# A change to a kernel

A Trainium2 kernel in raw Bass. Each change is traced through the code before it is run; then its result is given, and at the end why.

## The inputs

From the reference program:

~~~python
kernel_name = 'mk_adaln_d1_jaxref_r4_6be65d'
~~~

The reference program's inputs, by name, type and shape:

~~~text
L0_attn_x: float32 [2, 2048, 256]
L0_attn_Wq: float32 [256, 256]
L0_attn_Wk: float32 [256, 256]
L0_attn_Wv: float32 [256, 256]
L0_attn_Wo: float32 [256, 256]
L0_ffn_w1s: float32 [256, 1024]
L0_ffn_w2s: float32 [256, 1024]
L0_ffn_w3s: float32 [1024, 256]
L0_ffn_W1: float32 [8, 256, 1024]
L0_ffn_W2: float32 [8, 256, 1024]
L0_ffn_W3: float32 [8, 1024, 256]
L0_ffn_Wg: float32 [256, 8]
L0_c: float32 [2, 256]
L0_wmod: float32 [256, 1536]
~~~

## The kernel

This version passes the check below. Parts that the changes do not touch are left out, as marked.

~~~python
import concourse.bass as bass
from concourse import mybir
from contextlib import ExitStack
# ... lines 4 to 10 stand in the diff
ACT = mybir.ActivationFunctionType
AX = mybir.AxisListType
ds = bass.ds
P = 128
B, S, D = 2, 2048, 256
T = B * S
KD = D // P
H, HD = 16, 16
F = 1024
KF = F // P
E = 8
CHUNKS = T // P
TILE = 256
SUB = TILE // P
STEPS = T // TILE
TILES_MAX = T // TILE + E
# ... lines 27 to 34 stand in the diff
    def __init__(self, eng, sem, passed=0):
        self.eng, self.sem, self.passed, self.n = eng, sem, passed, 0
    def __call__(self, ins):
        ins.then_inc(self.sem, 1)
        self.n += 1
    def wait(self):
        self.eng.wait_ge(self.sem, self.passed + self.n)
    def step(self, ins):
        self(ins)
        self.wait()
class Tensors:
    def __init__(self, nc, stack):
        self.nc, self.stack = nc, stack
    def sb(self, name, shape, dtype=F32):
        return self.stack.enter_context(self.nc.sbuf_tensor(name, shape, dtype))
    def ps(self, name, shape):
        return self.stack.enter_context(self.nc.psum_tensor(name, shape, F32))
    def sem(self, name):
        return self.stack.enter_context(self.nc.semaphore(name))
# ... lines 54 to 60 left out
        last = nc.gpsimd.tensor_tensor(y, y, t, ALU.mult)
# ... lines 62 to 66 left out
def setup(nc, g, dram):
    with ExitStack() as stack:
        t = Tensors(nc, stack)
        cond = t.sb("cond", [P, KD, B])
        cond_e = t.sb("cond_e", [P, KD, B])
        cond_silu = t.sb("cond_silu", [P, KD, B])
# ... lines 73 to 79 stand in the diff
        row_ps = t.ps("row_ps", [P, 2, 512])
# ... lines 81 to 88 stand in the diff
                sp.dma_start(cond[:], dram["c"].rearrange("(k p) b -> p k b", p=P)).then_inc(cond_in, 16)
                sp.dma_start(wmod[:], dram["wmod"].rearrange("(k p) n -> p k n", p=P)).then_inc(wmod_in, 16)
                for i, w in enumerate(("wq", "wk", "wv")):
                    sp.dma_start(wqkv[:, :, i * D:(i + 1) * D],
                                 dram[w].rearrange("(k p) n -> p k n", p=P)).then_inc(wq_in, 16)
                sp.dma_start(g.wo[:], dram["wo"].rearrange("(k p) n -> p k n", p=P)).then_inc(wo_in, 16)
# ... lines 95 to 104 stand in the diff
                        n = min(10, SORTED // P - a)
# ... lines 106 to 112 stand in the diff
                nc.gpsimd.memset(zeros[:], 0.0).then_inc(zeroed, 1)
                order(nc.gpsimd.memset(g.ident[:], 0.0))
                order(nc.gpsimd.memset(g.mask[:], 0.0))
# ... lines 116 to 122 left out
                    pattern=[[-1, P]], channel_multiplier=1))
                order(nc.gpsimd.tensor_copy(g.identb[:], g.ident[:]))
# ... lines 125 to 135 stand in the diff
                                out=prev, in_=prev, compare_op=ALU.is_gt, fill=MASKED, base=0,
# ... lines 137 to 140 left out
                order.wait()
            @block.scalar
            def _(act):
                act.wait_ge(cond_in, 16)
                nc.scalar.activation(cond_e[:], cond[:], ACT.Exp, scale=-1.0).then_inc(act_done, 1)
                act.wait_ge(wq_in, 48)
                nc.scalar.activation(g.wqkv_hi[:, :, 0:D], wqkv[:, :, 0:D], ACT.Copy,
                                     scale=HD ** -0.5).then_inc(act_done, 1)
                nc.scalar.activation(g.wqkv_hi[:, :, D:3 * D], wqkv[:, :, D:3 * D], ACT.Copy).then_inc(act_done, 1)
            @block.vector
            def _(dve):
# ... lines 152 to 156 left out
                nc.vector.tensor_copy(
                    cond_wide[:], cond_silu[:].unsqueeze(3).broadcast_to([P, KD, B, P])).then_inc(silu_done, 1)
# ... lines 159 to 169 left out
                dve.wait_ge(row_used, B)
                order.wait()
# ... lines 172 to 178 left out
                order(nc.vector.scalar_tensor_tensor(
                    g.wqkv_lo[:, :, 0:D], wqkv[:, :, 0:D], HD ** -0.5, g.wqkv_hi[:, :, 0:D].bitcast(F32),
# ... lines 181 to 187 stand in the diff
                pe.wait_ge(silu_done, 1)
# ... lines 189 to 203 left out
def project(nc, g, dram):
    with ExitStack() as stack:
        t = Tensors(nc, stack)
        xn = t.sb("xn", [P, 2, SUB, D])
        h_t = t.sb("h_t", [P, 2, KD, TILE])
# ... lines 209 to 216 stand in the diff
        minus_half_var = t.sb("minus_half_var", [P, 2, SUB])
        guess = t.sb("guess", [P, 2, SUB], I32)
        rstd = t.sb("rstd", [P, 2, SUB])
        newt = t.sb("newt", [P, 2, SUB])
        h_ps = t.ps("h_ps", [P, KD, TILE])
        qk_ps = t.ps("qk_ps", [P, 2, 2, 512])
        v_ps = t.ps("v_ps", [P, 2, SUB, D])
        x_in = [t.sem(f"x_in{u}") for u in range(2)]
# ... lines 225 to 231 stand in the diff
            with eng.Fori(0, STEPS // 2 - 2) as k:
# ... lines 233 to 239 left out
        with nc.Block() as block:
            @block.sync
            def _(sp):
# ... lines 243 to 250 left out
                def body(n, u, k, last):
                    if inside(last, 4):
                        sp.wait_ge(x_in[u], 16 * (k + 2))
                        load(n + 4, u, k)
# ... lines 255 to 261 stand in the diff
                for u in range(2):
                    sp.wait_ge(qk_out[u], 16 * (STEPS // 2 + 1))
                    sp.wait_ge(v_out[u], 16 * (STEPS // 2 + 1))
# ... lines 265 to 277 stand in the diff
                    rsqrt(nc, order, rstd[:, u], guess[:, u], minus_half_var[:, u], newt[:, u],
# ... lines 279 to 282 left out
                    per = find_rstd(m, m % 2, m * per)
# ... lines 284 to 299 stand in the diff
                def evacuate_h(m, u, batch):
                    act.wait_ge(s["h_transposed"], m + 1)
                    for kd in range(KD):
# ... lines 303 to 305 left out
                        last_ins = nc.scalar.activation(h_hi[:, u, kd], h_ps[:, kd], ACT.Identity, bias=sh, scale=sc)
                    last_ins.then_inc(s["hi_ready"], 1)
                evacuate_h(0, 0, 0)
                def body(n, u, k, last):
                    if inside(last, 1):
                        evacuate_h(n + 1, 1 - u, (n + 1) // (STEPS // B))
                    act.wait_ge(s["qk_done"], n + 1)
                    act.wait_ge(qk_out[u], 16 * (k + 1))
                    for half in range(2):
                        last_ins = nc.scalar.activation(
                            qk[:, u, 0, 2 * half:2 * half + 2].rearrange("p m t -> p (m t)"),
                            qk_ps[:, u, half], ACT.Copy)
# ... lines 318 to 327 stand in the diff
                def take_stats(m, u, k, passed):
                    order = OwnOrder(dve, s["dve_own"], passed)
# ... lines 330 to 333 left out
                    order.wait()
# ... lines 335 to 337 left out
                    order.wait()
# ... lines 339 to 344 left out
                def normalise(m, u):
                    dve.wait_ge(s["rstd_ready"], m + 1)
                    for c in range(SUB):
                        last_ins = nc.vector.tensor_scalar(
                            xn[:, u, c], g.x[:, ds(m * SUB + c, 1), :].rearrange("p a d -> p (a d)"),
                            mean_var[:, u, c, 0:1], rstd[:, u, c:c + 1], ALU.subtract, ALU.mult)
                    last_ins.then_inc(s["xn_ready"], 1)
                def rest_of_h(m, u):
                    dve.wait_ge(s["hi_ready"], m + 1)
                    nc.vector.tensor_tensor(h_lo[:, u], h_t[:, u], h_hi[:, u].bitcast(F32),
                                            ALU.subtract).then_inc(s["lo_ready"], 1)
# ... lines 356 to 361 left out
                def body(n, u, k, last):
                    if inside(last, 1):
                        rest_of_h(n + 1, 1 - u)
                    if inside(last, 2):
                        dve.wait_ge(s["h_transposed"], n + 1)
# ... lines 367 to 369 left out
                    dve.wait_ge(s["qk_hi"], n + 1)
                    for half in range(2):
                        last_ins = nc.vector.tensor_tensor(
# ... lines 373 to 385 stand in the diff
                def transpose_h(m, u):
                    pe.wait_ge(s["xn_ready"], m + 1)
                    for kd in range(KD):
                        for c in range(SUB):
                            last_ins = nc.tensor.transpose(h_ps[:, kd, c * P:(c + 1) * P],
                                                           xn[:, u, c, kd * P:(kd + 1) * P], g.ident[:])
                    last_ins.then_inc(s["h_transposed"], 1)
                transpose_h(0, 0)
                def body(n, u, k, last):
# ... lines 395 to 397 left out
                    pe.wait_ge(s["qk_split"], n + 1)
                    for m in range(4):
# ... lines 400 to 406 stand in the diff
                                            [(h_hi[:, u, kd, cols], h_lo[:, u, kd, cols],
                                              g.wqkv_hi[:, kd, 2 * D:3 * D], g.wqkv_lo[:, kd, 2 * D:3 * D])
                                             for kd in range(KD)], None)
                    last_ins.then_inc(s["v_done"], 1)
# ... lines 411 to 416 left out
        last = nc.tensor.matmul(out, l_hi, r_hi, start=False, stop=(i == n - 1))
# ... lines 418 to 420 left out
def attend(nc, g, dram):
    with ExitStack() as stack:
# ... lines 423 to 435 stand in the diff
        stats = t.sb("stats2", [P, 6])
        mean_var = t.sb("mean_var2", [P, 2])
# ... lines 438 to 442 left out
        xn = t.sb("xn2", [P, D])
# ... lines 444 to 457 stand in the diff
        s = {n: t.sem("a_" + n) for n in names}
        LOADS = 9
        def chunks(eng, body, epilogue=None):
            body(0, 0, 0, True, False)
            body(1, 1, 0, False, False)
            with eng.Fori(1, CHUNKS // 2 - 1) as k:
                for u in range(2):
                    body(2 * k + u, u, k, False, False)
            body(CHUNKS - 2, 0, CHUNKS // 2 - 1, False, False)
            body(CHUNKS - 1, 1, CHUNKS // 2 - 1, False, True)
            if epilogue:
                epilogue(CHUNKS, 0)
        with nc.Block() as block:
            @block.sync
            def _(sp):
# ... lines 473 to 481 left out
                def store_h(c, u):
                    sp.wait_ge(s["h_ready"], c)
                    sp.dma_start(dram["h_rows"][ds(c * P - P, P), :], h[:, 1 - u, :]).then_inc(h_out[1 - u], 16)
                load(0, 0)
                load(1, 1)
                def body(c, u, k, first, last):
                    if not first:
                        store_h(c, u)
                    if not isinstance(c, int) or c + 2 < CHUNKS:
                        sp.wait_ge(s["pv_done"], 8 * c + 8 + 2)
                        load(c + 2, u)
                chunks(sp, body, store_h)
                for u in range(2):
# ... lines 495 to 501 stand in the diff
                    pool.sem_inc(h_out[u], 16)
                OWN = 13
                def after(c, u):
                    order = OwnOrder(pool, s["pool_own"], (c - 1) * OWN)
# ... lines 506 to 512 left out
                    nc.gpsimd.tensor_tensor(
                        h[:, 1 - u], h_mul[:], g.shift_b[:, ds(batch, 1), :].rearrange("p a d -> p (a d)"),
                        ALU.add).then_inc(s["h_ready"], 1)
                    assert order.n == OWN
                chunks(pool, lambda c, u, k, first, last: None if first else after(c, u), after)
# ... lines 518 to 538 stand in the diff
                        n = 8 * c + p
                        if not (last and p == PAIRS - 1):
# ... lines 541 to 575 stand in the diff
                    x = g.x[:, ds(c - 1, 1), :].rearrange("p a d -> p (a d)")
                    nc.vector.tensor_tensor(gated[:], wo_ps[:, D:2 * D],
                                            g.gate_a[:, ds(batch, 1), :].rearrange("p a d -> p (a d)"),
# ... lines 579 to 584 stand in the diff
                    order.wait()
                    apart(nc, g)
                    order.step(nc.vector.bn_aggr(mean_var[:], stats[:]))
                    order(nc.vector.tensor_scalar(minus_half_var[:], mean_var[:, 1:2], EPS, -0.5, ALU.add, ALU.mult))
                    order.step(nc.vector.tensor_scalar(var[:], mean_var[:, 1:2], EPS, None, ALU.add))
                    nc.vector.tensor_scalar(guess[:], var[:].bitcast(I32), 1, -1, ALU.logical_shift_right,
                                            ALU.bitwise_xor).then_inc(s["guess_ready"], 1)
                def normalise(c):
                    dve.wait_ge(s["rstd_ready"], c)
                    x = g.x[:, ds(c - 1, 1), :].rearrange("p a d -> p (a d)")
                    nc.vector.tensor_scalar(xn[:], x, mean_var[:, 0:1], rstd[:, 0:1], ALU.subtract,
                                            ALU.mult).then_inc(s["xn_ready"], 1)
# ... lines 597 to 641 stand in the diff
                    last_ins.then_inc(s["scored"], 1)
                def transpose_probs(n, p):
                    pe.wait_ge(s["exp_done"], n + 1)
                    for i in range(2):
                        for w in range(2):
                            last_ins = nc.tensor.transpose(pt_ps[:, p % 2, (2 * i + w) * P:(2 * i + w + 1) * P],
# ... lines 648 to 669 stand in the diff
                        last_ins = nc.tensor.transpose(wo_ps[:, kd * P:(kd + 1) * P], a[:, kd * P:(kd + 1) * P], g.ident[:])
                    last_ins.then_inc(s["att_transposed"], 1)
                def project_att(c):
                    pe.wait_ge(s["att_t_ready"], c)
                    for kd in range(KD):
                        last_ins = nc.tensor.matmul(wo_ps[:, D:2 * D], att_t[:, kd], g.wo[:, kd],
                                                    start=(kd == 0), stop=(kd == KD - 1))
                    last_ins.then_inc(s["wo_done"], 1)
                def transpose_h(c, u):
# ... lines 679 to 695 stand in the diff
                        n = 8 * c + p
                        if p == 1 and not first:
                            transpose_att(c)
                        if p == 3 and not first:
# ... lines 700 to 709 stand in the diff
                        if p == 7 and not first:
                            route_h(c)
                def epilogue(c, u):
                    transpose_att(c)
                    project_att(c)
                    transpose_h(c, u)
                    route_h(c)
                chunks(pe, body, epilogue)
def route(nc, g, dram):
    with ExitStack() as stack:
# ... lines 720 to 725 left out
        sums = t.sb("count_sums", [P, 2, CHUNKS, E])
# ... lines 727 to 732 left out
        raw_in, hi_done, lo_done, eight_ready, chosen, ranked, own = (
            t.sem("r_" + n) for n in ("raw_in", "hi_done", "lo_done", "eight_ready", "chosen", "ranked", "own"))
        with nc.Block() as block:
# ... lines 736 to 740 left out
            def _(act):
                for i in range(3):
                    act.wait_ge(raw_in, 48)
                    cols = slice(i * KD * F, (i + 1) * KD * F)
                    nc.scalar.activation(g.w_hi[:, 0, cols], g.raw[:, cols], ACT.Copy).then_inc(hi_done, 1)
            @block.gpsimd
            def _(pool):
# ... lines 748 to 750 left out
                for i in range(3):
                    pool.wait_ge(hi_done, i + 1)
                    cols = slice(i * KD * F, (i + 1) * KD * F)
                    nc.gpsimd.tensor_tensor(g.w_lo[:, 0, cols], g.raw[:, cols], g.w_hi[:, 0, cols].bitcast(F32),
                                            ALU.subtract).then_inc(lo_done, 1)
                pool.wait_ge(lo_done, 3)
# ... lines 757 to 806 left out
            def _(pe):
# ... lines 808 to 810 left out
                nc.tensor.matmul(count_ps[:, 0:CHUNKS * E], g.ones[:], flat, start=True, stop=True).then_inc(ranked, 1)
# ... lines 812 to 818 left out
def experts(nc, g, dram):
    with ExitStack() as stack:
# ... lines 821 to 832 left out
        h_ps = t.ps("e_h_ps", [P, KD, TILE])
# ... lines 834 to 837 left out
        s = {n: t.sem("e_" + n) for n in names}
        def tiles(eng, body, before=None):
# ... lines 840 to 843 left out
            def expert(e, slot, more):
                first = eng.value_load(g.bounds[0:1, ds(e, 1)], min_val=STEPS, max_val=STEPS + TILES_MAX - 1)
# ... lines 846 to 860 left out
        with nc.Block() as block:
            @block.sync
            def _(sp):
# ... lines 864 to 866 left out
                def body(i, slot, nxt, routed, last):
                    snap = (lambda v: v) if isinstance(i, int) else (lambda v: sp.snap(sp.to_reg(v)))
# ... lines 869 to 921 left out
            def _(act):
# ... lines 923 to 925 left out
                def body(i, slot, nxt, routed, last):
# ... lines 927 to 937 left out
                    if routed:
                        act.wait_ge(s["y_done"], i + 1)
                        act.wait_ge(s["y_out"], 16 * i)
                        nc.scalar.activation(y[:], y_ps[:, :, 0:D], ACT.Copy).then_inc(s["y_used"], 1)
# ... lines 942 to 944 left out
            def _(dve):
                def rest_of_h(i):
                    dve.wait_ge(s["h_hi_ready"], i + 1)
                    nc.vector.tensor_tensor(h_lo[:], h_ps[:], h_hi[:].bitcast(F32), ALU.subtract).then_inc(s["h_ready"], 1)
                def body(i, slot, nxt, routed, last):
                    def low(j):
                        dve.wait_ge(s["a_hi_done"], KF * i + j + 1)
                        nc.vector.tensor_tensor(a_lo[:, j], a[:, j % 3], a_hi[:, j].bitcast(F32),
                                                ALU.subtract).then_inc(s["a_ready"], 1)
# ... lines 954 to 963 left out
                    if not routed:
# ... lines 965 to 972 left out
                        nc.vector.tensor_tensor(x, x, gated[:], ALU.add).then_inc(s["gated_ready"], 1)
# ... lines 974 to 976 left out
            def _(pe):
                def transpose_h(i):
# ... lines 979 to 983 left out
                    ins.then_inc(s["h_transposed"], 1)
# ... lines 985 to 1012 left out
def combine(nc, g, dram):
    with ExitStack() as stack:
# ... lines 1015 to 1018 left out
        out = [t.sem(f"c_out{u}") for u in range(2)]
        fetched = [t.sem(f"c_fetched{u}") for u in range(2)]
        index_ready, used, ready, own = (t.sem("c_" + n) for n in ("index_ready", "used", "ready", "own"))
        with nc.Block() as block:
            @block.gpsimd
            def _(pool):
                pool.sem_inc(used, 2)
                with pool.Fori(0, CHUNKS // 2) as k:
                    for u in range(2):
# ... lines 1028 to 1030 left out
                        nc.gpsimd.tensor_copy(index[:, u], g.slots[:, ds(c, 1)]).then_inc(index_ready, 1)
# ... lines 1032 to 1038 left out
            def _(dve):
                with dve.Fori(0, CHUNKS // 2) as k:
                    for u in range(2):
# ... lines 1042 to 1044 left out
                        nc.vector.tensor_tensor(gated[:, u], routed[:, u],
                                                flat(g.gate_b[:, ds(c // (CHUNKS // B), 1), :]), ALU.mult).then_inc(used, 1)
                        dve.wait_ge(used, c + 3)
                        x = flat(g.x[:, ds(c, 1), :])
                        nc.vector.tensor_tensor(x, x, gated[:, u], ALU.add).then_inc(ready, 1)
            @block.sync
            def _(sp):
                with sp.Fori(0, CHUNKS // 2) as k:
                    for u in range(2):
                        c = 2 * k + u
                        sp.wait_ge(ready, c + 1)
                        sp.dma_start(dram["out"][ds(c * P, P), :],
                                     g.x[:, ds(c, 1), :].rearrange("p a d -> p (a d)")).then_inc(out[u], 16)
                for u in range(2):
                    sp.wait_ge(out[u], 16 * (CHUNKS // 2))
class Globals:
    def __init__(self, t):
        self.x = t.sb("x_res", [P, CHUNKS, D])
        self.ident = t.sb("ident", [P, P])
        self.before = t.sb("before", [P, P])
        self.ones = t.sb("ones", [P, P])
        self.magic = t.sb("magic", [P, SUB], I32)
        self.three_halves = t.sb("three_halves", [P, SUB])
        self.logits = t.sb("logits", [P, CHUNKS, E])
        self.scrap = t.sb("scrap", [P, 5])
# ... lines 1070 to 1077 stand in the diff
        self.wg = t.sb("wg_sb", [P, KD, E])
        self.shift_a = t.sb("shift_a", [P, B, KD])
# ... lines 1080 to 1083 left out
    def for_experts(self, t):
        self.slots = t.sb("slots", [P, CHUNKS], U32)
        self.bounds = t.sb("bounds", [P, E + 1], I32)
        self.w_hi = t.sb("w_hi", [P, 2, 3 * KD * F], F32R)
# ... lines 1088 to 1094 stand in the diff
    with ExitStack() as stack:
        g = Globals(Tensors(nc, stack))
# ... lines 1097 to 1129 left out
~~~

## The check

Each version is built for the chip and then run in the instruction-level simulator with its race detector on. The run must end, and the outputs must be finite and agree with the reference within bounds. A version can fail by a data race, a semaphore race, a deadlock, NaN or inf, wrong values, a read of memory that it has not written, or a refusal by the build. The simulator fills memory that was never written with NaN and refuses most reads of bytes that still belong to an earlier tile.

## Change 1, to the kernel above

~~~diff
--- before.py
+++ after.py
@@ -4,7 +4,6 @@
 F32 = mybir.dt.float32
 F32R = mybir.dt.float32r
 BF16 = mybir.dt.bfloat16
-F16 = mybir.dt.float16
 I32 = mybir.dt.int32
 U32 = mybir.dt.uint32
 ALU = mybir.AluOpType
@@ -27,8 +26,7 @@
 SORTED = (TILES_MAX + 1) * TILE
 EPS = 1e-5
 MASKED = -1e30
-VROW = 50
-VCOLS = 3 * HD + 1
+VROW = HD + 1
 PAIRS = H // 2
 RSQRT_MAGIC = 0x5F3759DF + 1
 class OwnOrder:
@@ -73,7 +71,7 @@
         cond_wide = t.sb("cond_wide", [P, KD, B, P])
         wmod = t.sb("wmod", [P, KD, 6 * D])
         wqkv = t.sb("wqkv", [P, KD, 3 * D])
-        zeros = t.sb("zeros", [P, 10, D])
+        zeros = g.zeros
         sign = t.sb("gate_sign", [P, B, D])
         size = t.sb("gate_size", [P, B, D])
         col_ps = t.ps("col_ps", [P, 512])
@@ -81,8 +79,9 @@
         cond_in, wmod_in, wq_in, wo_in = (t.sem(n) for n in ("cond_in", "wmod_in", "wq_in", "wo_in"))
         act_done, col_done, row_done, row_used = (
             t.sem(n) for n in ("s_act_done", "s_col_done", "s_row_done", "s_row_used"))
-        silu_done, dve_own, pool_own, zeroed, zero_out = (
-            t.sem(n) for n in ("silu_done", "s_dve_own", "s_pool_own", "zeroed", "zero_out"))
+        silu_done, dve_own, pool_own, zeroed = (
+            t.sem(n) for n in ("silu_done", "s_dve_own", "s_pool_own", "zeroed"))
+        pad_out, zero_out = g.pad_out, g.zero_out
         with nc.Block() as block:
             @block.sync
             def _(sp):
@@ -95,10 +94,9 @@
                 sp.dma_start(g.wg[:], dram["wg"].rearrange("(k p) n -> p k n", p=P)).then_inc(wo_in, 16)
                 sp.wait_ge(zeroed, 1)
                 sp.dma_start(dram["qk"].rearrange("a f t -> (a f) t")[:, 0:P].rearrange("(m p) t -> p m t", p=P),
-                             zeros[:, 0:4, :].rearrange("p a (c t) -> p (a c) t", t=P)).then_inc(zero_out, 16)
+                             zeros[:, 0:4, :].rearrange("p a (c t) -> p (a c) t", t=P)).then_inc(pad_out, 16)
                 sp.dma_start(dram["v"][0:P, :],
-                             zeros[:, 0:2, :].rearrange("p a b -> p (a b)")[:, 0:H * VROW // 2].bitcast(BF16)
-                             ).then_inc(zero_out, 16)
+                             zeros[:, 0:2, :].rearrange("p a b -> p (a b)")[:, 0:H * VROW]).then_inc(pad_out, 16)
                 for name in ("h_sorted", "y_sorted"):
                     rows = dram[name].rearrange("(a p) d -> p a d", p=P)
                     for a in range(0, SORTED // P, 10):
@@ -106,7 +104,7 @@
                         sp.dma_start(rows[:, a:a + n, :], zeros[:, 0:n, :]).then_inc(zero_out, 16)
                 sp.wait_ge(cond_in, 16)
                 sp.wait_ge(wo_in, 32)
-                sp.wait_ge(zero_out, 16 * (2 + 2 * -(-SORTED // P // 10)))
+                sp.wait_ge(pad_out, 32)
             @block.gpsimd
             def _(pool):
                 order = OwnOrder(pool, pool_own)
@@ -125,11 +123,11 @@
                 order(nc.gpsimd.affine_select(
                     out=g.before[:], in_=g.before[:], compare_op=ALU.is_gt, fill=0.0, base=0,
                     pattern=[[1, P]], channel_multiplier=-1))
-                for m in range(16):
+                for m in range(2):
                     for head in range(2):
                         prev = g.mask[:, m, head * 256:head * 256 + P]
                         own = g.mask[:, m, head * 256 + P:head * 256 + 2 * P]
-                        if m % (S // TILE) == 0:
+                        if m == 0:
                             order(nc.gpsimd.memset(prev, MASKED))
                         else:
                             order(nc.gpsimd.affine_select(
@@ -181,7 +179,6 @@
                     ALU.mult, ALU.subtract))
                 order(nc.vector.tensor_tensor(g.wqkv_lo[:, :, D:3 * D], wqkv[:, :, D:3 * D],
                                               g.wqkv_hi[:, :, D:3 * D].bitcast(F32), ALU.subtract))
-                order(nc.vector.memset(g.v_ones[:], 1.0))
                 order.wait()
             @block.tensor
             def _(pe):
@@ -209,8 +206,7 @@
         h_hi = t.sb("h_hi", [P, 2, KD, TILE], F32R)
         h_lo = t.sb("h_lo", [P, 2, KD, TILE], F32R)
         qk = t.sb("qk_hilo", [P, 2, 2, 4, TILE], F32R)
-        v_rows = t.sb("v_rows", [P, 2, SUB, H, VROW], BF16)
-        v_rest = t.sb("v_rest", [P, 2, SUB, D])
+        v_rows = t.sb("v_rows", [P, 2, SUB, H, VROW])
         stats = t.sb("stats", [P, 2, SUB, 6])
         mean_var = t.sb("mean_var", [P, 2, SUB, 2])
         var = t.sb("var", [P, 2, SUB])
@@ -225,7 +221,7 @@
         qk_out = [t.sem(f"qk_out{u}") for u in range(2)]
         v_out = [t.sem(f"v_out{u}") for u in range(2)]
         names = ("guess_ready", "rstd_ready", "xn_ready", "h_transposed", "hi_ready", "lo_ready",
-                 "qk_done", "v_done", "qk_hi", "v_0", "v_1", "qk_split", "v_rest_ready", "v_split", "dve_own",
+                 "qk_done", "v_done", "qk_hi", "qk_split", "v_ready", "ones_ready", "dve_own",
                  "pool_own")
         s = {n: t.sem("p_" + n) for n in names}
         def steps(eng, body):
@@ -255,7 +251,7 @@
                     sp.wait_ge(s["qk_split"], n + 3)
                     sp.dma_start(dram["qk"].rearrange("a (m p) t -> p (a m) t", p=P)[:, :, ds(n * TILE + P, TILE)],
                                  qk[:, u].rearrange("p a m t -> p (a m) t").bitcast(F32)).then_inc(qk_out[u], 16)
-                    sp.wait_ge(s["v_split"], n + 3)
+                    sp.wait_ge(s["v_ready"], n + 3)
                     sp.dma_start(dram["v"][ds(n * TILE + P, TILE), :].rearrange("(s p) c -> p s c", p=P),
                                  v_rows[:, u].rearrange("p s h c -> p s (h c)")).then_inc(v_out[u], 16)
                 steps(sp, body)
@@ -265,13 +261,12 @@
             @block.gpsimd
             def _(pool):
                 pool.sem_inc(s["qk_split"], 2)
-                pool.sem_inc(s["v_rest_ready"], 2)
-                pool.sem_inc(s["v_split"], 2)
+                pool.sem_inc(s["v_ready"], 2)
                 for u in range(2):
                     pool.sem_inc(qk_out[u], 16)
                     pool.sem_inc(v_out[u], 16)
                 for u in range(2):
-                    nc.gpsimd.tensor_copy(v_rows[:, u, :, :, 3 * HD:VROW], g.v_ones[:])
+                    nc.gpsimd.memset(v_rows[:, u, :, :, HD:VROW], 1.0).then_inc(s["ones_ready"], 1)
                 def find_rstd(m, u, passed):
                     order = OwnOrder(pool, s["pool_own"], passed)
                     pool.wait_ge(s["guess_ready"], m + 1)
@@ -284,16 +279,6 @@
                 def body(n, u, k, last):
                     if inside(last, 3):
                         find_rstd(n + 3, 1 - u, (n + 3) * per)
-                    pool.wait_ge(s["v_rest_ready"], n + 3)
-                    nc.gpsimd.tensor_tensor(g.scrap[:, 2:3], g.scrap[:, 1:2], g.scrap[:, 1:2], ALU.add)
-                    rest = v_rest[:, u].rearrange("p s (h d) -> p s h d", h=H)
-                    nc.gpsimd.tensor_copy(v_rows[:, u, :, :, HD:2 * HD], rest).then_inc(s["v_1"], 1)
-                    pool.wait_ge(s["v_1"], n + 1)
-                    for c in range(SUB):
-                        last_ins = nc.gpsimd.tensor_tensor(
-                            v_rows[:, u, c, :, 2 * HD:3 * HD], rest[:, c],
-                            v_rows[:, u, c, :, HD:2 * HD], ALU.subtract)
-                    last_ins.then_inc(s["v_split"], 1)
                 steps(pool, body)
             @block.scalar
             def _(act):
@@ -318,10 +303,8 @@
                     last_ins.then_inc(s["qk_hi"], 1)
                     act.wait_ge(s["v_done"], n + 1)
                     act.wait_ge(v_out[u], 16 * (k + 1))
-                    for c in range(SUB):
-                        last_ins = nc.scalar.activation(v_rows[:, u, c, :, 0:HD],
-                                                        v_ps[:, u, c].rearrange("p (h d) -> p h d", h=H), ACT.Copy)
-                    last_ins.then_inc(s["v_0"], 1)
+                    nc.scalar.activation(v_rows[:, u, :, :, 0:HD], v_ps[:, u].rearrange("p c (h d) -> p c h d", h=H),
+                                         ACT.Copy).then_inc(s["v_ready"], 1)
                 steps(act, body)
             @block.vector
             def _(dve):
@@ -373,13 +356,6 @@
                             qk[:, u, 1, 2 * half:2 * half + 2].rearrange("p m t -> p (m t)"), qk_ps[:, u, half],
                             qk[:, u, 0, 2 * half:2 * half + 2].rearrange("p m t -> p (m t)").bitcast(F32), ALU.subtract)
                     last_ins.then_inc(s["qk_split"], 1)
-                    dve.wait_ge(s["v_0"], n + 1)
-                    dve.wait_ge(s["v_split"], n + 1)
-                    for c in range(SUB):
-                        last_ins = nc.vector.tensor_tensor(
-                            v_rest[:, u, c].rearrange("p (h d) -> p h d", h=H),
-                            v_ps[:, u, c].rearrange("p (h d) -> p h d", h=H), v_rows[:, u, c, :, 0:HD], ALU.subtract)
-                    last_ins.then_inc(s["v_rest_ready"], 1)
                 steps(dve, body)
             @block.tensor
             def _(pe):
@@ -400,7 +376,7 @@
                         products(nc, qk_ps[:, u, m // 2, (m % 2) * TILE:(m % 2 + 1) * TILE],
                                  [(g.wqkv_hi[:, kd, m * P:(m + 1) * P], g.wqkv_lo[:, kd, m * P:(m + 1) * P],
                                    h_hi[:, u, kd], h_lo[:, u, kd]) for kd in range(KD)], s["qk_done"] if m == 3 else None)
-                    pe.wait_ge(s["v_rest_ready"], n + 1)
+                    pe.wait_ge(s["v_ready"], n + 1)
                     for c in range(SUB):
                         cols = slice(c * P, (c + 1) * P)
                         last_ins = products(nc, v_ps[:, u, c],
@@ -423,13 +399,11 @@
         t = Tensors(nc, stack)
         q_stack = t.sb("q_stack", [4 * HD, 2, H, P], F32R)
         k_stack = t.sb("k_stack", [4 * HD, 2, H, 2 * P], F32R)
-        v_win = t.sb("v_win", [P, 2, 2, H * VROW], BF16)
-        neg_max = t.sb("neg_max", [P, 2, 2])
+        v_win = t.sb("v_win", [P, 2, 2, H * VROW])
+        neg_max = t.sb("neg_max", [P, 4, 2])
         probs = t.sb("probs", [P, 2, 2, 2 * P])
-        pt_hi = t.sb("pt_hi", [P, 2, 4, P], F16)
-        pt_lo = t.sb("pt_lo", [P, 2, 4, P], F16)
+        probs_t = t.sb("probs_t", [P, 2, 4, P])
         sums = t.sb("inv_sums", [P, 2, PAIRS])
-        att_raw = t.sb("att_raw", [P, 2, PAIRS, HD])
         att = t.sb("att", [P, 2, PAIRS, HD])
         att_t = t.sb("att_t", [P, KD, P])
         gated = t.sb("gated", [P, D])
@@ -444,14 +418,13 @@
         h_mul = t.sb("h_mul", [P, D])
         h = t.sb("h2", [P, 2, D])
         h_t = t.sb("h2_t", [P, KD, P])
-        s_ps = t.ps("s_ps", [P, 2, 512])
+        s_ps = t.ps("s_ps", [P, 4, 512])
         pt_ps = t.ps("pt_ps", [P, 2, 512])
-        o_ps = t.ps("o_ps", [P, 2, 512])
+        o_ps = t.ps("o_ps", [P, 512])
         wo_ps = t.ps("wo_ps", [P, 512])
-        h_ps = t.ps("h2_ps", [P, 512])
         qkv_in = [t.sem(f"qkv_in{u}") for u in range(2)]
         h_out = [t.sem(f"h_out{u}") for u in range(2)]
-        names = ("scored", "max_ready", "exp_done", "p_transposed", "hi_done", "lo_done", "pv_done", "o_used",
+        names = ("scored", "max_ready", "exp_done", "p_transposed", "p_t_ready", "pv_done", "inverse_ready",
                  "att_ready", "att_transposed", "att_t_ready", "wo_done", "wo_used", "guess_ready",
                  "rstd_ready", "xn_ready", "h_ready", "h_transposed", "h_t_ready", "logits_done",
                  "logits_used", "dve_own", "pool_own")
@@ -495,7 +468,7 @@
                     sp.wait_ge(h_out[u], 16 * (CHUNKS // 2 + 1))
             @block.gpsimd
             def _(pool):
-                for name, n in (("p_transposed", 2), ("pv_done", 2), ("o_used", 2), ("att_transposed", 1),
+                for name, n in (("p_transposed", 2), ("pv_done", 2), ("att_ready", 2), ("att_transposed", 1),
                                 ("wo_used", 1), ("logits_used", 1)):
                     pool.sem_inc(s[name], n)
                 for u in range(2):
@@ -518,21 +491,12 @@
             @block.scalar
             def _(act):
                 def exps(n, p):
-                    r = p % 2
                     act.wait_ge(s["max_ready"], n + 1)
                     act.wait_ge(s["p_transposed"], n + 1)
                     for i in range(2):
-                        last_ins = nc.scalar.activation(probs[:, r, i], s_ps[:, r, i * 2 * P:(i + 1) * 2 * P],
-                                                        ACT.Exp, bias=neg_max[:, r, i:i + 1])
+                        last_ins = nc.scalar.activation(probs[:, p % 2, i], s_ps[:, p % 4, i * 2 * P:(i + 1) * 2 * P],
+                                                        ACT.Exp, bias=neg_max[:, p % 4, i:i + 1])
                     last_ins.then_inc(s["exp_done"], 1)
-                def att_evac(c):
-                    act.wait_ge(s["att_transposed"], c + 1)
-                    nc.scalar.activation(att_t[:].rearrange("p k t -> p (k t)"), wo_ps[:, 0:D],
-                                         ACT.Copy).then_inc(s["att_t_ready"], 1)
-                def h_evac(c):
-                    act.wait_ge(s["h_transposed"], c)
-                    nc.scalar.activation(h_t[:].rearrange("p k t -> p (k t)"), h_ps[:, 0:D],
-                                         ACT.Copy).then_inc(s["h_t_ready"], 1)
                 exps(0, 0)
                 def body(c, u, k, first, last):
                     for p in range(PAIRS):
@@ -541,35 +505,33 @@
                             exps(n + 1, p + 1)
                         act.wait_ge(s["p_transposed"], n + 3)
                         act.wait_ge(s["pv_done"], n + 1)
-                        nc.scalar.activation(pt_hi[:, p % 2].rearrange("p a t -> p (a t)"), pt_ps[:, p % 2],
-                                             ACT.Copy).then_inc(s["hi_done"], 1)
-                        if p == 1 and not first:
-                            att_evac(c)
-                        if p == 7 and not first:
-                            h_evac(c)
-                def epilogue(c, u):
-                    att_evac(c)
-                    h_evac(c)
-                chunks(act, body, epilogue)
+                        nc.scalar.activation(probs_t[:, p % 2].rearrange("p a t -> p (a t)"), pt_ps[:, p % 2],
+                                             ACT.Copy).then_inc(s["p_t_ready"], 1)
+                chunks(act, body)
             @block.vector
             def _(dve):
                 def row_max(n, p):
                     dve.wait_ge(s["scored"], n + 1)
-                    nc.vector.tensor_reduce(neg_max[:, p % 2, :], s_ps[:, p % 2].rearrange("p (i t) -> p i t", i=2),
+                    nc.vector.tensor_reduce(neg_max[:, p % 4, :], s_ps[:, p % 4].rearrange("p (i t) -> p i t", i=2),
                                             AX.X, ALU.max, negate=True).then_inc(s["max_ready"], 1)
-                def evacuate_o(c, half, order):
+                def evacuate_o(c, half):
                     dve.wait_ge(s["pv_done"], 8 * c + 4 * half + 4 + 2)
-                    o = o_ps[:, half, 0:PAIRS * VROW].rearrange("p (h c) -> p h c", h=PAIRS)
-                    order(nc.vector.tensor_reduce(
-                        att_raw[:, half], o[:, :, 0:3 * HD].rearrange("p h (a d) -> p h d a", a=3), AX.X, ALU.add))
-                    nc.vector.reciprocal(sums[:, half], o[:, :, 3 * HD]).then_inc(s["o_used"], 1)
-                    order.wait()
-                    dve.wait_ge(s["o_used"], 2 * c + half + 3)
+                    o = o_ps[:, half * PAIRS * VROW:(half + 1) * PAIRS * VROW].rearrange("p (h c) -> p h c", h=PAIRS)
+                    nc.vector.reciprocal(sums[:, half], o[:, :, HD]).then_inc(s["inverse_ready"], 1)
                     if half == 0:
                         dve.wait_ge(s["att_transposed"], c + 1)
+                    dve.wait_ge(s["inverse_ready"], 2 * c + half + 1)
                     nc.vector.tensor_tensor(
-                        att[:, half], att_raw[:, half], sums[:, half].unsqueeze(2).broadcast_to([P, PAIRS, HD]),
+                        att[:, half], o[:, :, 0:HD], sums[:, half].unsqueeze(2).broadcast_to([P, PAIRS, HD]),
                         ALU.mult).then_inc(s["att_ready"], 1)
+                def att_evac(c):
+                    dve.wait_ge(s["att_transposed"], c + 1)
+                    nc.vector.tensor_copy(att_t[:].rearrange("p k t -> p (k t)"), wo_ps[:, 0:D]
+                                          ).then_inc(s["att_t_ready"], 1)
+                def h_evac(c):
+                    dve.wait_ge(s["h_transposed"], c)
+                    nc.vector.tensor_copy(h_t[:].rearrange("p k t -> p (k t)"), wo_ps[:, 0:D]
+                                          ).then_inc(s["h_t_ready"], 1)
                 def residual(c, order):
                     dve.wait_ge(s["wo_done"], c)
                     batch = (c - 1) // (CHUNKS // B)
@@ -579,6 +541,8 @@
                                             ALU.mult).then_inc(s["wo_used"], 1)
                     dve.wait_ge(s["wo_used"], c + 1)
                     order(nc.vector.tensor_tensor(x, x, gated[:], ALU.add))
+                def statistics(c, order):
+                    x = g.x[:, ds(c - 1, 1), :].rearrange("p a d -> p (a d)")
                     order.wait()
                     apart(nc, g)
                     order(nc.vector.bn_stats(stats[:], x))
@@ -597,45 +561,55 @@
                 def keep_logits(c):
                     dve.wait_ge(s["logits_done"], c)
                     nc.vector.tensor_copy(g.logits[:, ds(c - 1, 1), :].rearrange("p a e -> p (a e)"),
-                                          h_ps[:, D:D + E]).then_inc(s["logits_used"], 1)
-                row_max(0, 0)
-                row_max(1, 1)
-                EVAC, RES = 1, 5
+                                          o_ps[:, H * VROW:H * VROW + E]).then_inc(s["logits_used"], 1)
+                for p in range(3):
+                    row_max(p, p)
+                RES = 5
                 def body(c, u, k, first, last):
+                    order = OwnOrder(dve, s["dve_own"], RES * (c - 1))
                     for p in range(PAIRS):
                         n = 8 * c + p
-                        dve.wait_ge(s["hi_done"], n + 1)
-                        nc.vector.tensor_tensor(pt_lo[:, p % 2].rearrange("p a t -> p (a t)"), pt_ps[:, p % 2],
-                                                pt_hi[:, p % 2].rearrange("p a t -> p (a t)"),
-                                                ALU.subtract).then_inc(s["lo_done"], 1)
-                        if not (last and p >= PAIRS - 2):
-                            row_max(n + 2, p)
+                        if not (last and p >= PAIRS - 3):
+                            row_max(n + 3, (p + 3) % PAIRS)
                         if p == 0 and not first:
-                            evacuate_o(c - 1, 1, OwnOrder(dve, s["dve_own"], (2 * EVAC + RES) * (c - 1) + EVAC))
+                            evacuate_o(c - 1, 1)
+                        if p == 1 and not first:
+                            att_evac(c)
                         if p == 3 and not first:
-                            residual(c, OwnOrder(dve, s["dve_own"], (2 * EVAC + RES) * (c - 1) + 2 * EVAC))
+                            residual(c, order)
+                        if p == 4 and not first:
+                            statistics(c, order)
                         if p == 4:
-                            evacuate_o(c, 0, OwnOrder(dve, s["dve_own"], (2 * EVAC + RES) * c))
+                            evacuate_o(c, 0)
                         if p == 5 and not first:
                             normalise(c)
                         if p == 7 and not first:
+                            h_evac(c)
                             keep_logits(c)
                 def epilogue(c, u):
-                    evacuate_o(c - 1, 1, OwnOrder(dve, s["dve_own"], (2 * EVAC + RES) * (c - 1) + EVAC))
-                    residual(c, OwnOrder(dve, s["dve_own"], (2 * EVAC + RES) * (c - 1) + 2 * EVAC))
+                    order = OwnOrder(dve, s["dve_own"], RES * (c - 1))
+                    evacuate_o(c - 1, 1)
+                    att_evac(c)
+                    residual(c, order)
+                    statistics(c, order)
                     normalise(c)
+                    h_evac(c)
                     keep_logits(c)
                 chunks(dve, body, epilogue)
             @block.tensor
             def _(pe):
                 def scores(n, p, u, k, guard=True):
-                    r = p % 2
+                    r = p % 4
+                    PER_BATCH = CHUNKS // B // 2
                     if p == 0:
                         pe.wait_ge(qkv_in[u], 16 * LOADS * (k + 1))
                     if guard:
-                        pe.wait_ge(s["exp_done"], n - 1)
-                    mask = g.mask[:, ds(k, 1), :].rearrange("p a t -> p (a t)") if u == 0 else g.mask[:, 1, :]
-                    nc.tensor.matmul(s_ps[:, r], g.identb[:], mask, start=True, stop=False)
+                        pe.wait_ge(s["exp_done"], n - 3)
+                    which = 1 if u else (k + PER_BATCH - 1) // PER_BATCH - k // PER_BATCH
+                    if not isinstance(which, int):
+                        which = pe.snap(pe.to_reg(which), min_val=0, max_val=1)
+                    nc.tensor.matmul(s_ps[:, r], g.identb[:], g.mask[:, ds(which, 1), :].rearrange("p a t -> p (a t)"),
+                                     start=True, stop=False)
                     for i in range(2):
                         last_ins = nc.tensor.matmul(s_ps[:, r, i * 2 * P:(i + 1) * 2 * P], q_stack[:, u, 2 * p + i],
                                                     k_stack[:, u, 2 * p + i], start=False, stop=(i == 1))
@@ -648,22 +622,20 @@
                                                            probs[:, p % 2, i, w * P:(w + 1) * P], g.ident[:])
                     last_ins.then_inc(s["p_transposed"], 1)
                 def weigh(c, n, p, u):
-                    pe.wait_ge(s["lo_done"], n + 1)
+                    pe.wait_ge(s["p_t_ready"], n + 1)
                     half = p // 4
                     if p % 4 == 0:
-                        pe.wait_ge(s["o_used"], 2 * c + half + 1)
+                        pe.wait_ge(s["att_ready"], 2 * c + half - 1 + 2)
                     for i in range(2):
                         head = 2 * p + i
-                        col = (head % PAIRS) * VROW
+                        col = head * VROW
                         for w in range(2):
-                            for part, pt in enumerate((pt_lo, pt_hi)):
-                                last_ins = nc.tensor.matmul(
-                                    o_ps[:, half, col:col + VCOLS], pt[:, p % 2, 2 * i + w],
-                                    v_win[:, u, w, head * VROW:head * VROW + VCOLS],
-                                    start=(w == 0 and part == 0), stop=(w == 1 and part == 1))
+                            last_ins = nc.tensor.matmul(
+                                o_ps[:, col:col + VROW], probs_t[:, p % 2, 2 * i + w],
+                                v_win[:, u, w, head * VROW:(head + 1) * VROW], start=(w == 0), stop=(w == 1))
                     last_ins.then_inc(s["pv_done"], 1)
                 def transpose_att(c):
-                    pe.wait_ge(s["att_ready"], 2 * c)
+                    pe.wait_ge(s["att_ready"], 2 * c + 2)
                     pe.wait_ge(s["wo_used"], c)
                     a = att[:].rearrange("p a h d -> p (a h d)")
                     for kd in range(KD):
@@ -679,17 +651,18 @@
                     pe.wait_ge(s["h_ready"], c)
                     pe.wait_ge(s["logits_used"], c)
                     for kd in range(KD):
-                        last_ins = nc.tensor.transpose(h_ps[:, kd * P:(kd + 1) * P], h[:, 1 - u, kd * P:(kd + 1) * P],
+                        last_ins = nc.tensor.transpose(wo_ps[:, kd * P:(kd + 1) * P], h[:, 1 - u, kd * P:(kd + 1) * P],
                                                        g.ident[:])
                     last_ins.then_inc(s["h_transposed"], 1)
                 def route_h(c):
                     pe.wait_ge(s["h_t_ready"], c)
                     for kd in range(KD):
-                        last_ins = nc.tensor.matmul(h_ps[:, D:D + E], h_t[:, kd], g.wg[:, kd],
+                        last_ins = nc.tensor.matmul(o_ps[:, H * VROW:H * VROW + E], h_t[:, kd], g.wg[:, kd],
                                                     start=(kd == 0), stop=(kd == KD - 1))
                     last_ins.then_inc(s["logits_done"], 1)
                 scores(0, 0, 0, 0, guard=False)
                 scores(1, 1, 0, 0, guard=False)
+                scores(2, 2, 0, 0, guard=False)
                 transpose_probs(0, 0)
                 def body(c, u, k, first, last):
                     for p in range(PAIRS):
@@ -700,10 +673,11 @@
                             project_att(c)
                         if p == 7 and not first:
                             transpose_h(c, u)
-                        if p < PAIRS - 2:
-                            scores(n + 2, p + 2, u, k)
+                        guard = not (first and p == 0)
+                        if p < PAIRS - 3:
+                            scores(n + 3, p + 3, u, k, guard)
                         elif not last:
-                            scores(n + 2, p + 2 - PAIRS, 1 - u, k + u)
+                            scores(n + 3, p + 3 - PAIRS, 1 - u, k + u)
                         if not (last and p == PAIRS - 1):
                             transpose_probs(n + 1, (p + 1) % PAIRS)
                         weigh(c, n, p, u)
@@ -1070,8 +1044,9 @@
         self.gate_b = t.sb("gate_b", [P, B, D])
     def for_attention(self, t):
         self.identb = t.sb("identb", [P, P], BF16)
-        self.mask = t.sb("mask", [P, 16, 512], BF16)
-        self.v_ones = t.sb("v_ones", [P, SUB, H, 2], BF16)
+        self.mask = t.sb("mask", [P, 2, 512], BF16)
+        self.zeros = t.sb("zeros", [P, 10, D])
+        self.pad_out, self.zero_out = t.sem("pad_out"), t.sem("zero_out")
         self.wqkv_hi = t.sb("wqkv_hi", [P, KD, 3 * D], F32R)
         self.wqkv_lo = t.sb("wqkv_lo", [P, KD, 3 * D], F32R)
         self.wo = t.sb("wo_sb", [P, KD, D])
@@ -1088,7 +1063,7 @@
         self.w_lo = t.sb("w_lo", [P, 2, 3 * KD * F], F32R)
         self.raw = t.sb("w_raw", [P, 3 * KD * F])
 def adaln_block(nc, dram, stages=9):
-    for name, shape, dtype in (("qk", [2, 2 * D, T + P], F32), ("v", [T + P, H * VROW], BF16),
+    for name, shape, dtype in (("qk", [2, 2 * D, T + P], F32), ("v", [T + P, H * VROW], F32),
                                ("h_rows", [T, D], F32), ("h_sorted", [SORTED, D], F32),
                                ("y_sorted", [SORTED, D], F32)):
         dram[name] = nc.dram_tensor(name + "_scratch", shape, dtype, kind="Internal").ap()
~~~

### Trace

1. Hunks in order.
- F16 dropped; `VROW = HD + 1` = 17, fp32.
- Setup: `zeros = g.zeros`; semaphore `zero_out` splits into `pad_out` and `zero_out`. The final wait becomes `sp.wait_ge(pad_out, 32)`.
- Mask loop and tile 16→2; `v_ones` memset removed.
- Project: `v_rows` fp32, `v_rest` and its Pool and Vector stages removed; `v_0`, `v_1`, `v_split`, `v_rest_ready` become `v_ready`; `ones_ready` added.
- Attend: `s_ps` 4 banks, `neg_max` 4 slots, `o_ps` one bank, `h_ps` removed (h transposes into `wo_ps`, logits into `o_ps`), `probs_t` fp32, evacuations of att and h moved from Scalar to Vector, scores three pairs ahead, mask index `which`.
- Globals: `zeros`, two semaphores; scratch `v` fp32.

2. PSUM space: `s_ps` 4 + `pt_ps` 2 + `o_ps` 1 + `wo_ps` 1 = 8 banks, exactly the size. `o_ps` uses 16·17 = 272 columns plus 8 logits = 280 of 512. It fits.

3. SBUF: the mask goes from 16·512·2 = 16384 B to 2048 B per partition, while `zeros` adds 10·256·4 = 10240 B to the longer-lived set. `v_win` grows from 3200·2 = 6400 B to 2·2·272·4 = 4352 B, so it actually shrinks; `probs_t` is 2·4·128·4 = 4096 B against two F16 tiles of 2048 B each. Net growth is negative in the attention lifetime, so no sum is needed.

4. Zero fills. Are the loads of zeros into `h_sorted` and `y_sorted` complete before other use? Each is `sp.dma_start(rows[:, a:a + n, :], zeros[:, 0:n, :]).then_inc(zero_out, 16)`. SORTED = 25·256 = 6400 rows, 50 blocks, so 5 DMAs per name, 10 in all, 160 on `zero_out`. Before, setup's SP waited for 16·(2+10) = 192. Now it waits only `pad_out` ≥ 32, which counts the two pad DMAs.

5. Could another line wait for `g.zero_out`? The attribute is made in a `+` line of `for_attention`, and the version before has no such attribute. The left-out lines are the same in both versions, and no `+` line waits on it. So the 160 increments are met by no wait. The Trainium skill's DMA page says the completion semaphore is what gives order: neither a shared queue nor engine orders one DMA after another.

6. Consequence: the ten DMAs write the scratch `h_sorted` and `y_sorted`, which later stages must fill and read, with no wait on `zero_out` in between. Which instruction writes the sorted rows lies in lines left out, but `y_sorted` and `h_sorted` have no use apart from such accesses. They also read `g.zeros`, whose SBUF is held only for the attention stage if the left-out driver releases it there; that line is not printed. Either way the writes to DRAM may be unordered with later accesses.

7. `o_ps` sharing one bank. Vector's `evacuate_o(c, 0)` waits `pv_done` ≥ 8c+6; with the initial 2, that is `weigh` of p=3 done. Tensor then goes to p=4: `pe.wait_ge(s["att_ready"], 2 * c + half - 1 + 2)` gives 2c+2. `att_ready` starts at 2 and gains two per chunk, so 2c+2 means chunk c-1 is done, not (c, 0). For c=0: wait 2, already true.

8. So `weigh(0, 4, 4, 0)` writes columns 68..84 of the bank while Vector reads columns 0..67, for the reciprocal and then the multiply. Is there another wait? `weigh` waits `p_t_ready` 5, which Scalar gives from transposes; `scores(7, 7)` waits `exp_done` ≥ 4, and `exps` needs `max_ready`. Vector does `row_max(7)` before `evacuate_o(0, 0)` at p=4, so no row max up to n=7 depends on that evacuation. Tensor may reach p=4 freely. The columns are disjoint, but the bank and all quadrants are the same. The Trainium skill's PSUM page says TensorE write against VectorE read on one bank and quadrant is a collision even at disjoint columns. Before, `o_ps[:, half]` was a bank per half.

9. Same bank again at p=0: `weigh(c, p=0)` waits 2c+1, so `evacuate_o(c-1, 1)` may still read. `keep_logits(c)` reads columns 272..279 while the next chunk's `weigh` p=0 needs only 2c+3, given by `evacuate_o(c, 0)` earlier. Two more overlaps.

10. Accumulation in the bank: each `start=True` clears bits, but each head's two matmuls are adjacent, as are the two of `route_h`; no open group is cut. Values survive.

11. `wo_ps` reuse: `transpose_h(c)` waits `h_ready` c, which follows `residual(c)`'s read. The next `transpose_att` follows `route_h`'s wait on `h_t_ready`, so `h_evac` has read. This closes.

12. Scores ring: `scores(n+3)` waits `exp_done` ≥ n, so exponent n-1, the slot's former user, is done; `neg_max` slot reuse follows through `scored`. First trip: n=3 is unguarded and slot 3 is fresh. Mask index: PER_BATCH=8; k=0 gives 0, k=1 gives 1, k=8 gives 15//8 - 1 = 0, k=15 gives 22//8 - 1 = 1. Correct.

13. `ones_ready`: no printed wait. The first store waits `v_ready` 3, which comes from Scalar through Vector's normalisation, itself after `find_rstd`'s Pool instructions issued behind the memsets. Each core finishes its own share in turn, so the chain suggests order, though no direct wait exists. This is less certain than step 4.

14. Deadlock: `transpose_att(c)` waits 2c+2, the state after `evacuate_o(c-1, 1)` at Vector p=0, whose `pv_done` 8c+2 is met. `evacuate_o` half 0 waits `att_transposed` c+1 with initial 1, met by p=1. No cycle appears.

15. Weighing: the loss of the `zero_out` wait may be a fault, and the `o_ps` bank overlap is ordered by nothing from chunk 0. The bank overlap comes first in time, and its accesses are unordered. Numbers and shapes look sound. The forecast is a data race.

Verdict before the run: it fails with a data race (chance of passing: 10 in 100).

### Result

The version failed with a data race.

~~~text
PsumBankConflict: PSUM bank conflict (core 0): DVE READ(o_ps) and the earlier PE WRITE(o_ps) both use PSUM bank 6, partitions 0-31, and nothing orders them: the earlier instruction is PE instruction #724 and engine DVE is only synchronized with PE instructions through #716.
Prior Instruction I-2546 :  PE Matmult out=[dt.float32@o_ps_set+153:[[512, 128], [1, 17]]] in=[dt.float32@v_win_set+425:[[1088, 128], [1, 17]], dt.float32@probs_t_set+384:[[1024, 128], [1, 128]]] start_tensor_calc=False stop_tensor_calc=True tile_size=(128, 128) tile_position=(0, 0)  update:S[a_pv_done]++1
Current Instruction I-2063 : DVE Reciprocal wait:S[a_pv_done]>=6 out=[dt.float32@inv_sums_set:[[16, 128], [1, 8]]] in=[dt.float32@o_ps_set+16:[[512, 128], [17, 8]]]  update:S[a_inverse_ready]++1
Prior Instruction Traceback:
  File 
~~~

## Trying a fix

Steps 7 and 8 found it: PE #724, offset 153, is head 9 of `weigh(0, 4, 4, 0)`, unordered with the DVE Reciprocal, synchronized through #716. Step 8's columns should be 136 onward against 0..135. `weigh` must await the preceding evacuation; step 5's lost `zero_out` wait returns after attention.

~~~diff
--- before.py
+++ after.py
@@ -467,4 +467,5 @@
                 for u in range(2):
                     sp.wait_ge(h_out[u], 16 * (CHUNKS // 2 + 1))
+                sp.wait_ge(g.zero_out, 16 * 2 * -(-SORTED // P // 10))
             @block.gpsimd
             def _(pool):
@@ -626,5 +627,5 @@
                     half = p // 4
                     if p % 4 == 0:
-                        pe.wait_ge(s["att_ready"], 2 * c + half - 1 + 2)
+                        pe.wait_ge(s["att_ready"], 2 * c + half + 2)
                     for i in range(2):
                         head = 2 * p + i
~~~

Starting at 2, `att_ready` reaches 2c+2 after `evacuate_o(c - 1, 1)` and 2c+3 after `evacuate_o(c, 0)`. The first also follows `keep_logits(c - 1)`, so all readers of the bank are covered. Deadlock is the new risk: at p=0 and p=4 Vector first needs `row_max(n + 3)`, whose scores precede `weigh`, so no cycle appears. The ten fills supply exactly 160. Numerical bounds and later stages remain untested, but passing is likely. Chance of passing: 86 in 100.

The patched version passed the check.

The pass confirms that awaiting the preceding evacuation cures the reported overlap; the patched version was not run on a chip. The same line orders step 9's two overlaps, which no run reported. It gives up weighing one half while the other is evacuated. The added `g.zero_out` wait was not tested alone: its need rests on accesses to the sorted rows in left-out lines, so neither that need nor step 6 is proven.

## Why change 1 failed

The rule, from the message and the Trainium skill's PSUM page, is that two engines' accesses to one bank and quadrant must be ordered, whatever the columns. Before the change, `o_ps[:, half]` gave each half its own bank, and `o_used` guarded its reuse. On a chip, accesses that coincide would do harm: that page measures PSUM_COLLISION and wrong read data for this pairing, disjoint columns included.

The trace in hindsight. Steps 7 and 8 decided it: the `weigh` wait already true at c=0, and one bank for both halves. Step 8 is false in "columns 68..84" and "columns 0..67", as the try corrects.

Step 3 says `v_win` "grows", although its own figures shrink.

Step 4's count of 160 holds. Steps 6 and 15 treat the lost `zero_out` wait as a possible fault, but the accesses in question stand in left-out lines. The failing run stopped at the bank conflict, and the patched version has the wait back.

Step 9's overlaps follow from the printed waits; no run reported them. Step 13's doubt is answered for the checker alone: the patched version adds no wait on `ones_ready` and passed.

To carry over. When accumulators that had a PSUM bank each are packed into one bank, recheck every two accesses by different engines to one quadrant of that bank, reads against reads and disjoint columns included, and compute each reuse wait with its initial increments, from the first chunk on.
